# A change to a kernel

A Trainium2 kernel in raw Bass. Each change is traced through the code before it is run; then its result is given, and at the end why.

## The inputs

The reference program's inputs, by name, type and shape:

~~~text
x: float32 [64, 64, 128]
ctx_1024: float32 [64, 64, 128]
mask_Bx1x1xS2_bf1: bool [64, 1, 1, 64]
g_xattn: float32 [2]
g_ffn: float32 [2]
L0_xattn_Wq: float32 [128, 128]
L0_xattn_bq: float32 [128]
L0_xattn_Wqa: float32 [128, 16]
L0_xattn_bqa: float32 [16]
L0_xattn_Wk: float32 [128, 128]
L0_xattn_bk: float32 [128]
L0_xattn_Wka: float32 [128, 16]
L0_xattn_bka: float32 [16]
L0_xattn_Wv: float32 [128, 128]
L0_xattn_bv: float32 [128]
L0_xattn_Wt: float32 [128, 128]
L0_xattn_bt: float32 [128]
L0_xattn_Wp: float32 [128, 128]
L0_xattn_bp: float32 [128]
L0_ffn_W_router: float32 [128, 8]
L0_ffn_b_router: float32 [8]
L0_ffn_W1: float32 [8, 128, 512]
L0_ffn_b1: float32 [8, 512]
L0_ffn_W2: float32 [8, 512, 128]
L0_ffn_b2: float32 [8, 128]
L1_xattn_Wq: float32 [128, 128]
L1_xattn_Wk: float32 [128, 128]
L1_xattn_Wv: float32 [128, 128]
L1_xattn_Wo: float32 [128, 128]
L1_ffn_router_w: float32 [8, 128]
L1_ffn_w1: float32 [8, 128, 512]
L1_ffn_w2: float32 [8, 512, 128]
~~~

## The kernel

This version passes the check below. Parts that the changes do not touch are left out, as marked.

~~~python
from contextlib import ExitStack
import concourse.bass as bass
from concourse import mybir
ALU = mybir.AluOpType
ACT = mybir.ActivationFunctionType
F32 = mybir.dt.float32
F16 = mybir.dt.float16
U32 = mybir.dt.uint32
I32 = mybir.dt.int32
U8 = mybir.dt.uint8
AX = mybir.AxisListType.X
ds = bass.ds
P = 128
D = 128
SEQ = 64
NB = 64
NTOK = NB * SEQ
NT = NTOK // P
CT_TILES = 4
CHUNK = CT_TILES * P
NC = NTOK // CHUNK
# ... lines 22 to 26 left out
E, FF, TOPK = 8, 512, 2
FC = FF // P
SLOTS = NTOK * TOPK
TILE = 256
CAP = NTOK + TILE
ROW16 = 2 * D + 4
TILES = (SLOTS // TILE + E, SLOTS // TILE)
FIX0 = E * CAP
XS_ROWS = E * CAP + E * TILE
DUMMY = SLOTS
Y_ROWS = SLOTS + 2 * E * TILE
WSCALE = 256.0
# ... lines 39 to 47 left out
HEAD0 = 5
YCOLS = 1024
XS_LEAD = 8
# ... lines 51 to 54 left out
def build(nc, A, out):
    ctx = ExitStack()
    with ctx:
        def sb(name, shape, dt=F32):
            return ctx.enter_context(nc.sbuf_tensor(name, shape, dt))
        def sem(name):
            return ctx.enter_context(nc.semaphore(name))
        xs = [nc.dram_tensor(f"xs{l}", [XS_ROWS, ROW16 // 2], U32).ap() for l in range(2)]
        ys = [nc.dram_tensor(f"ys{l}", [Y_ROWS, D], F32).ap() for l in range(2)]
        qk_dram = [nc.dram_tensor(n, [NC, QK_ROWS, HG, CHUNK], F16).ap() for n in ("q_parts", "k_parts")]
        nmax_dram = nc.dram_tensor("max_rows", [2, HG, HG, HG * CHUNK], F16).ap()
        mask_dram = nc.dram_tensor("mask_row", [NT, P], F16).ap()
        X = sb("X", [P, NT, D + E])
        XN = sb("XN", [P, NT, D])
# ... lines 69 to 78 left out
        b1 = sb("b1", [P, E * FC])
        g4 = sb("g4", [P, 4])
        gt = sb("gt", [P, 4])
        ident = sb("ident", [P, P])
        ident16 = sb("ident16", [P, P], F16)
        tri16 = sb("tri16", [P, P], F16)
        ones16 = sb("ones16", [P, P], F16)
# ... lines 86 to 107 left out
        sel16 = sb("sel16", [P, NT, E], F16)
        cum16 = sb("cum16", [P, E], F16)
# ... lines 110 to 116 left out
        pack = sb("pack", [P, 2, CT_TILES, TOPK, ROW16], F16)
        turn = sb("turn", [1, XS_LEAD])
        zrow = sb("zrow", [P, ROW16], F16)
# ... lines 120 to 140 left out
        mask16 = sb("mask16", [NT, P], F16)
        mask_bias = sb("mask_bias", [P, NT])
        w1h = sb("w1h", [P, E * FF], F16)
        w1l = sb("w1l", [P, E * FF], F16)
        w2 = sb("w2", [P, E * FF])
        WORK = int(109.5 * 1024)
        work = sb("work", [P, WORK // 4])
        def at(kb, shape, dt=F32):
            size = {F32: 4, U32: 4, F16: 2}[dt]
            n = 1
            for s in shape:
                n *= s
            a = int(kb * 256)
            assert a + n * size // 4 <= WORK // 4, (kb, shape)
            v = work[:, a:a + n * size // 4]
            if dt is not F32:
                v = v.bitcast(dt)
            names = "abcdef"[:len(shape)]
            if len(shape) > 1:
                v = v.rearrange(f"p ({' '.join(names)}) -> p {' '.join(names)}",
                                **{k: s for k, s in zip(names[1:], shape[1:])})
            return v
# ... lines 163 to 170 left out
        g32 = at(68, [NB, 32])
# ... lines 172 to 178 left out
        centre = at(89.5, [D])
        crow_lg = at(82, [E])
        crow = at(83, [D])
        qb = at(83.5, [2])
        kb16 = at(84, [H])
        btq = at(102.5, [D])
        pq = at(84.25, [NB])
        pkv = at(84.5, [NB])
        smx = at(84.75, [H])
        ssum = at(84.85, [16])
        srec = at(84.95, [16])
        uT = at(85.5, [2, CHUNK])
        w1raw = at(90, [2, FF])
        padt = at(94, [E, 2, ROW16], F16)
        b2b = at(104, [E * D])
# ... lines 194 to 199 stand in the diff
        qmask = at(0, [2, HG, HG, CHUNK], F16)
        kmask = at(77.5, [2, HG, HG, CHUNK], F16)
        oTs = at(44, [2, 4 * SEQ])
        q3 = at(32, [2, HG, CHUNK], F16)
        k3 = w2[:, 0:3 * HG * CHUNK // 2].bitcast(F16).rearrange("p (u r n) -> p u r n", u=3, r=HG)
        rmaxq = at(48, [2, CT_TILES, H])
        nmax = at(48.5, [CT_TILES * H])
        nmax16 = at(48.75, [2, CT_TILES * H], F16)
        nmaxT = at(49, [P], F16)
        orec = at(49.25, [H])
        onorm = at(49.5, [H * DH])
        oT = at(50.5, [2, P])
        v9 = at(68, [2, CT_TILES, H, 2, DH + 1])
        xnT1 = at(40, [2, CHUNK])
        q16 = [w[:, 2 * s * CHUNK:2 * (s + 1) * CHUNK].rearrange("p (h n) -> p h n", h=2)
               for w, s in ((w1l, 0), (w1l, 1), (w1h, 0), (w1h, 1), (w1h, 2), (w1h, 3), (w1l, 2), (w1l, 3))]
        k16 = at(28, [NC, 2, CHUNK], F16)
        pack_more = at(4, [2, CT_TILES, TOPK, ROW16], F16)
        w1raw1 = w2[:, 3 * HG * CHUNK // 2:3 * HG * CHUNK // 2 + 2 * FF].rearrange("p (u n) -> p u n", u=2)
        pexp = XN[:, NT // 2:NT, :].rearrange("p (u t) d -> p u (t d)", u=2)
        PS = ctx.enter_context(nc.psum_tensor("PS", [P, 8, 512], F32))
# ... lines 221 to 223 left out
        w_late = sem("w_late")
# ... lines 225 to 232 left out
        c_ps, c_done = sem("c_ps"), sem("c_done")
        soft = {k: sem(f"soft_{k}") for k in ("logits", "shifted", "exp", "weights", "wT", "blocks", "pooled",
                                              "pooled_sb", "projected", "head_prod")}
        gsem = {k: sem(f"g_{k}") for k in ("moving", "ps", "sb")}
        v_ps, u_done = sem("v_ps"), sem("u_done")
        att_ps, x1_done = sem("att_ps"), sem("x1_done")
        gates = sem("gates")
        fold_in = sem("fold_in")
        rt = [{k: sem(f"r{l}_{k}") for k in ("xn", "mask", "rank", "rank_read", "ranked", "count", "packed")}
              for l in range(2)]
        table, gap, gap_exp = (sem(f"r_{k}") for k in ("table", "gap", "exp"))
        x_plus = sem("x_plus")
        scat = [[sem(f"scat{l}_{u}") for u in range((4, 2)[l])] for l in range(2)]
        tails = sem("tails")
        zero, filled = sem("zero"), sem("filled")
# ... lines 248 to 259 stand in the diff
        x_ff = [sem(f"x_ff{l}") for l in range(2)]
        xn3, x3t_ps, x3t_sb = sem("xn3"), sem("x3t_ps"), sem("x3t_sb")
        qk_ps, qk_hi, qk_lo = sem("qk_ps"), sem("qk_hi"), sem("qk_lo")
        qk_out = [sem(f"qk_out{u}") for u in range(2)]
        mask_rows, mask_T, mask_sb, mask_out = (sem(f"mask_{k}") for k in ("rows", "T", "sb", "out"))
        blank, xnT1_read = sem("blank"), sem("xnT1_read")
        ones_in = sem("ones_in")
        qk_in = [sem(f"qk_in{u}") for u in range(2)]
        qm_in = [sem(f"qm_in{u}") for u in range(2)]
        q_blank, k_blank = sem("q_blank"), sem("k_blank")
        n_out = sem("n_out")
        n_in = sem("n_in")
        v9_ps, v9_sb = sem("v9_ps"), sem("v9_sb")
        s_ps, s_max = sem("s_ps"), sem("s_max")
        n_ready, nT_ps, nT_sb = sem("n_ready"), sem("nT_ps"), sem("nT_sb")
        st_ps, p_done = sem("st_ps"), sem("p_done")
        av_ps, av_sb, head_ps, o_norm = (sem(k) for k in ("av_ps", "av_sb", "head_ps", "o_norm"))
        oT_ps, oT_sb, o_ps, x3_done = sem("oT_ps"), sem("oT_sb"), sem("o_ps"), sem("x3_done")
        stored = sem("stored")
# ... lines 279 to 281 left out
        y_spare.append(XN[:, NT - YCOLS // D:NT, :].rearrange("p t d -> p (t d)"))
        def y_slot(l, c):
# ... lines 284 to 288 left out
            return yc[:, c % 4, :, :, :], ff["xin"][c % 4], 32 * (before[1] + rounds[1] - 1) + 16 * (c // 4 + 1)
# ... lines 290 to 292 left out
        def wait(engine, s, value):
            if not (isinstance(value, int) and value == 0):
                engine.wait_ge(s, value)
        def expert_tiles(engine, l, step):
            for q in range(XS_LEAD):
                step(0, q)
            with engine.Fori(1, TILES[l] // XS_LEAD) as i:
                for q in range(XS_LEAD):
                    step(i, q)
        def tiles(c):
            return slice(c * CT_TILES, (c + 1) * CT_TILES)
        def cols(c):
            return slice(c * CHUNK, (c + 1) * CHUNK)
        def pair(p):
            return slice(2 * p * CT_TILES, (2 * p + 2) * CT_TILES)
# ... lines 308 to 325 left out
        NL = 4
        NW = 8
        ORDER = [s_.split() for s_ in (
# ... lines 329 to 331 left out
            "keys 1/values 1/scale 0/scale 1/attend 0/attend 1/key_logits 1/add 0/split 5/add 1/route 0/values 2/scale 2/"
            "values 3/scale 3/attend 2/attend 3/logits 1 1/exp 1 1/weights 1 1/choose 0/add 2/add 3/pool 1 1/pooled 1 1/"
            "rows 0/route 1/heads 1 1/values 4/scale 4/values 5/scale 5/attend 4/attend 5/choose 1/rows 1/add 4/add 5/"
            "values 6/scale 6/values 7/scale 7/attend 6/attend 7/split 6/route 2/choose 2/add 6/add 7/rows 2/split 7/"
# ... lines 336 to 374 left out
        def _(pool):
# ... lines 376 to 393 left out
            g.affine_select(out=tri16[:], in_=tri16[:], compare_op=ALU.is_gt, fill=0.0, base=0,
                            pattern=[[1, P]], channel_multiplier=-1)
            then(g.affine_select(out=hmask[:], in_=hmask[:], compare_op=ALU.is_ge, fill=0.0, base=0,
                                 pattern=[[-DH, H]], channel_multiplier=1))
            g.affine_select(out=hmask[:], in_=hmask[:], compare_op=ALU.is_ge, fill=0.0, base=DH - 1,
                            pattern=[[DH, H]], channel_multiplier=-1)
            g.iota(expert_i[:], [[CAP, E]], base=0, channel_multiplier=0)
            g.iota(rev_i[:], [[-1, E]], base=E, channel_multiplier=0)
            g.iota(id_tok[:], [[TOPK * P, NT], [1, TOPK]], base=0, channel_multiplier=TOPK)
            g.iota(id_pad[:], [[TILE, 2 * E], [P, 2]], base=DUMMY, channel_multiplier=1)
            g.iota(pos_i[:], [[P, 80]], base=0, channel_multiplier=0)
            g.iota(lane_i[:], [[1, 1]], base=0, channel_multiplier=1)
            then(g.iota(eidx_i[:, 1, 0:TILES[1]], [[1, E], [0, TILES[1] // E]], base=0, channel_multiplier=0))
            g.tensor_copy(expert_row[:], expert_i[:])
            g.tensor_copy(rev[:], rev_i[:])
            g.tensor_copy(pos128[:], pos_i[:])
# ... lines 410 to 416 stand in the diff
            pool.wait_ge(consts, 2)
            for e in range(2):
                g.dma_start(w1raw[:, e, :], A["w1_0"][e]).then_inc(w1_in[0][e], 16)
            g.dma_start(xs[0][FIX0:FIX0 + E * TILE, :].rearrange("(s u p) n -> p s u n", u=2, p=P),
                        padt.bitcast(U32)).then_inc(spare, 16)
            pool.wait_ge(spare, 16)
            g.tensor_copy(pid[:, :, :, D:D + 1], id_pad[:, 0:E, :].unsqueeze(3)).then_inc(consts, 1)
            def scatter(l, c, parts=range(CT_TILES), terms=range(TOPK)):
                pool.wait_ge(pack_lo, l * NC + c + 1)
                if 1 in terms:
                    pool.wait_ge(rt[l]["packed"], c + 1)
                pool.wait_ge(rt[l]["ranked"], group_of(l, c) + 1)
                for s in parts:
                    for k in terms:
                        T = c * CT_TILES + s
# ... lines 432 to 434 left out
            def experts(l):
                def step(i, q):
                    pool.wait_ge(ff["yrow"][q % 2], (i + before[l]) * (XS_LEAD // 2) + q // 2 + 1)
                    g.tensor_tensor(turn[:, q:q + 1], lane[0:1, :], lane[0:1, :], ALU.mult).then_inc(ff["turn"][0], 1)
                    for u in range(2):
                        g.indirect_dma_start(
                            ys[l], bass.IndirectOffsetOnAxis(xin[:, q, u, :].bitcast(U32)[:, D:D + 1], 0),
                            yrow[:, q, u, :], None).then_inc(ff["stored"][q], 16)
# ... lines 443 to 475 left out
            for q in range(HEAD0):
# ... lines 477 to 480 left out
            for q in range(HEAD0, HEAD):
                head_gathered(q)
            experts(1)
        def load_rows(sp, l, i_tile, q):
            for u in range(2):
                r = sp.value_load(rows_i[0:1, ds(i_tile * 2 + u, 1)], min_val=0, max_val=XS_ROWS - P)
                sp.dma_start(xin[:, q, u, :].bitcast(U32), xs[l][ds(r, P), :]).then_inc(ff["xin"][q], 16)
# ... lines 488 to 493 left out
        def _(sp):
            def parts_store(which, c, parts16, s_):
                for third, part in enumerate(QK_PARTS[which]):
                    rows = qk_dram[which][c, third * 32:(third + 1) * 32]
                    sp.dma_start(rows.rearrange("i r n -> (i r) n"), parts16[:, part, :]).then_inc(s_, 16)
# ... lines 499 to 510 left out
            sp.dma_start(b1[:], A["b1"]).then_inc(w_late, 16)
            sp.dma_start(b2b, A["b2"].partition_broadcast(P)).then_inc(w_late, 16)
            sp.dma_start(mask_u8[:], A["mask"]).then_inc(w_late, 16)
            sp.dma_start(w2[:].rearrange("p (e c d) -> p e c d", e=E, c=FC),
                         A["w2_0"].rearrange("e (c p) d -> p e c d", p=P)).then_inc(w_late, 16)
# ... lines 516 to 525 left out
            for e in range(E):
                r = sp.value_load(tail_i[0:1, e:e + 1], min_val=0, max_val=XS_ROWS - TILE)
                sp.dma_start(xs[0][ds(r, TILE), :].rearrange("(u p) n -> p u n", p=P), padt[:, e, :, :].bitcast(U32)).then_inc(tails, 16)
# ... lines 529 to 532 left out
            def experts(l):
                def step(i, q):
                    wait(sp, ff["stored"][q], (i + before[l]) * STORED)
                    load_rows(sp, l, i * XS_LEAD + q, q)
                for q in range(0 if l == 0 else HEAD, XS_LEAD):
                    step(0, q)
                with sp.Fori(1, rounds[l]) as i:
                    for q in range(XS_LEAD):
# ... lines 541 to 544 left out
                for q in range(XS_LEAD):
                    sp.wait_ge(ff["stored"][q], STORED * (before[l] + rounds[l]))
# ... lines 547 to 601 left out
            for c in range(NC):
# ... lines 603 to 608 left out
                elif c == 3:
# ... lines 610 to 621 left out
            sp.dma_start(w2[:].rearrange("p (e c d) -> p e c d", e=E, c=FC),
                         A["w2_1"].rearrange("e (c p) d -> p e c d", p=P)).then_inc(w2_in, 16)
# ... lines 624 to 632 left out
            sp.wait_ge(stored, 16 * NC)
        @block.tensor
        def _(pe):
            t = nc.tensor
            def mm(o, lhsT, rhs, start=True, stop=True):
                return t.matmul(o, lhsT, rhs, start=start, stop=stop, skip_group_check=True)
# ... lines 639 to 641 left out
            mm(PS[:, 4, 0:H], wqT, wa[:, 0, :])
            mm(PS[:, 4, D:2 * D], wtT, wp)
            mm(PS[:, 4, 2 * D:3 * D], wqT, wp)
            mm(PS[:, 5, 0:D], btq, wp)
            mm(PS[:, 5, 2 * D:2 * D + 2 * E], centre, wr[:].rearrange("p l e -> p (l e)"))
            mm(PS[:, 5, D:D + 1], wa32[:, 0, :, :].rearrange("p j h -> p (j h)"), bcol[:, 0:1]).then_inc(fold_ps, 1)
            def q_logits(c):
# ... lines 649 to 651 left out
                mm(PS[j:j + 32, 6 + c // 4, :], wqqa, xnT[:, cols(c)]).then_inc(soft["logits"], 1)
            def load(c):
# ... lines 654 to 656 left out
                for s in range(CT_TILES):
                    ins = t.transpose(PS[:, XT_BANK[c], s * P:(s + 1) * P], XN[:, c * CT_TILES + s, :], ident[:])
# ... lines 659 to 671 left out
            def fold_router():
                pe.wait_ge(gates, 2)
                for i, l in enumerate((0, 0, 0, 1)):
                    ins = mm(PS[:, 4, i * E:(i + 1) * E], foldT[:, i, :], wrc[:, l, :])
# ... lines 676 to 685 left out
            def pool_(r, a):
                src, w = ((XN, wq), (ctx_tok, wk))[r]
# ... lines 688 to 692 left out
                for T in range(a * NT // 2, (a + 1) * NT // 2):
                    ins = mm(PF[:, 1024 + T * 32:1024 + (T + 1) * 32], src[:, T, :],
# ... lines 695 to 697 left out
                mm(PS[:, 4 + a, :], w, xp[:, a * 512:(a + 1) * 512]).then_inc(soft["projected"], 1)
            def keys(a):
                pe.wait_ge(gsem["moving"], a + 1)
                mm(PS[:, 2 + a, :], wkT, gp.rearrange("p b h -> p (b h)")[:, a * 512:(a + 1) * 512])
                pqv = pq.rearrange("p (a j b) -> p a j b", a=2, j=4)
                for j in range(4):
                    ins = mm(PS[32 * j:32 * j + 32, a, 0:CB], wka_bk, pqv[:, a, j, :])
                ins.then_inc(gsem["ps"], 1)
            def key_logits(a):
                pe.wait_ge(gsem["sb"], a + 1)
                for b in range(a * NB // 2, (a + 1) * NB // 2):
                    c, bb = b // CB, b % CB
                    j = 32 * (c % 4)
                    ins = mm(PS[j:j + 32, 6 + a, bb * SEQ:(bb + 1) * SEQ], g32[:, b, :], ctT[:, b * SEQ:(b + 1) * SEQ])
                ins.then_inc(soft["logits"], 1)
            def values(c):
# ... lines 714 to 716 left out
                mm(PS[:, V_BANK[c], :], wv, ctT[:, cols(c)]).then_inc(v_ps, 1)
            def attended(c):
# ... lines 719 to 724 left out
                for s in range(CT_TILES):
                    o = attended_ps(c)[:, s // 2, s % 2, :]
                    T = c * CT_TILES + s
                    mm(o, uT[:, c % 2, s * P:(s + 1) * P], wtp, stop=False)
                    ins = mm(o, xnT[:, T * P:(T + 1) * P], wqp, start=False)
                ins.then_inc(att_ps, 1)
            def route_rank(l, p):
# ... lines 732 to 737 left out
                mm(o, ones16[:], bc(cum16[:], 1, n), stop=False)
                for back in range(1, n):
                    mm(o[:, back:n, :], ones16[:], sel[:, 0:n - back, :], start=False, stop=False)
                mm(o, tri16[:], sel, start=False).then_inc(rt[l]["rank"], 1)
            def route_total(l):
                pe.wait_ge(rt[l]["count"], GROUPS[l])
                mm(PS[:, BANK_RANK[l], TOTAL0:TOTAL0 + E], ones16[:], cum16[:]).then_inc(rt[l]["rank"], 1)
            def key_parts(c):
# ... lines 746 to 748 left out
                mm(PS[:, BANK_K[c % 2], :], wk1T, ctT[:, cols(c)]).then_inc(qk_ps, 1)
            for step, m, n in ORDER:
                if step == "load":
                    load(m)
                elif step == "table":
                    route_total(0)
                elif step == "keyparts":
                    key_parts(2 * m)
                    key_parts(2 * m + 1)
                elif step == "weights":
                    weights_transposed(m, n)
                elif step == "pool":
                    pool_(m, n)
                elif step == "keys":
                    keys(m)
                elif step == "key_logits":
                    key_logits(m)
                elif step == "fold":
                    (fold_transposed, fold_router)[m]()
                elif step == "choose":
                    route_rank(0, m)
                elif step == "values":
                    values(m)
                elif step == "attend":
                    attended(m)
# ... lines 774 to 781 stand in the diff
                    if l == 1 and q < HEAD and isinstance(i, int) and i == 0:
                        pe.wait_ge(head_in[q][0], head_in[q][1] + 32)
                    else:
                        pe.wait_ge(f["xin"][q], (i + i0) * 32 + (0 if l == 1 and q < HEAD else 32))
                    wait(pe, f["xT_sb"][v], m)
                    o = PS[:, v, 0:TILE].bitcast(F16).rearrange("p (h u n) -> p h u n", h=2, u=2)
                    for u in range(2):
                        for h in range(2):
                            ins = t.transpose(o[:, h, u, :], xin[:, q, u, h * D:(h + 1) * D], ident16[:])
                    ins.then_inc(f["xT"][v], 1)
                def up(i, q, e):
                    v, m = q % 2, (i + i0) * (XS_LEAD // 2) + q // 2
                    pe.wait_ge(f["xT_sb"][v], m + 1)
                    wait(pe, f["hid"][v], m)
                    for c in range(FC):
                        o = PF[:, (2 + 2 * v) * 512 + c * TILE:(2 + 2 * v) * 512 + (c + 1) * TILE]
                        for k, (w, h) in enumerate(((w1h, 0), (w1h, 1), (w1l, 0))):
# ... lines 799 to 811 stand in the diff
                def round_(i, first, last):
                    for q in range(XS_LEAD):
                        late = first and l == 1 and q == HEAD0 - 1
                        if q < XS_LEAD - 1:
                            if not late:
                                gather(i, q + 1)
                        elif not last:
                            gather(i + 1, 0)
                        up(i, q, expert(i * XS_LEAD + q))
                        if q >= 1:
                            down(i, q - 1, expert(i * XS_LEAD + q - 1))
                        elif not first:
                            down(i - 1, XS_LEAD - 1, expert(i * XS_LEAD - 1))
                        if late:
                            gather(i, q + 1)
                n = TILES[l] // XS_LEAD
# ... lines 828 to 832 left out
                down(n - 1, XS_LEAD - 1, expert(TILES[l] - 1))
# ... lines 834 to 836 left out
            def query_transposed(c):
# ... lines 838 to 840 left out
                for s in range(CT_TILES):
                    ins = t.transpose(PS[:, BANK_X3[c % 2], s * P:(s + 1) * P], XN[:, c * CT_TILES + s, :], ident[:])
                ins.then_inc(x3t_ps, 1)
            def query_projected(c):
# ... lines 845 to 847 left out
                mm(PS[:, BANK_Q[c % 2], :], wq1T, xnT1[:, c % 2, :]).then_inc(qk_ps, 1)
                for s in range(CT_TILES):
                    T = c * CT_TILES + s
                    ins = mm(PS[:, BANK_LG, T * E:(T + 1) * E], xnT1[:, c % 2, s * P:(s + 1) * P], wrc[:, 1, :])
# ... lines 852 to 860 left out
            def scores(T):
# ... lines 862 to 866 left out
                for b in range(2):
                    q_ = slice(s * P + b * SEQ, s * P + (b + 1) * SEQ)
                    for r in range(HG):
                        ins = mm(PF[b * SEQ:(b + 1) * SEQ, r * 256:(r + 1) * 256], q3[0:97, c % 2, r, q_],
                                 kmask[0:97, c % 2, :, r, q_])
                ins.then_inc(s_ps, 1)
            def scores_by_key(T):
# ... lines 874 to 879 left out
                for b in range(2):
                    q_ = slice(s * P + b * SEQ, s * P + (b + 1) * SEQ)
                    for r in range(HG):
                        ins = mm(PF[b * SEQ:(b + 1) * SEQ, 1024 + r * 256:1024 + (r + 1) * 256],
                                 k3[0:104, c % 3, r, q_], qmask[0:104, c % 2, :, r, q_])
                ins.then_inc(st_ps, 1)
            def weigh(T):
# ... lines 887 to 894 left out
                for r in range(HG):
                    for j in range(HG):
                        h = r * HG + j
                        ins = mm(WEIGHTED_PS[32 * j:32 * j + VB, r * SEQ:(r + 1) * SEQ],
# ... lines 899 to 901 left out
            def heads_by_query(T):
# ... lines 903 to 905 left out
                for r in range(HG):
                    for b in range(2):
                        o = HEADS_PS[b * SEQ:(b + 1) * SEQ, r * HG * (DH + 1):(r + 1) * HG * (DH + 1)]
                        ins = mm(o.rearrange("p (j n) -> p j n", j=HG), oTs[:, T % 2, r * SEQ:(r + 1) * SEQ],
# ... lines 910 to 917 left out
            def project_heads(T):
# ... lines 919 to 921 left out
                mm(PS[:, 6, 0:DE], oT[:, T % 2, :], wox[:]).then_inc(o_ps, 1)
            for g in range(G0, G1):
                if 0 <= g < NT:
                    if g == 0:
                        pe.wait_ge(qk_lo, 2 * NC)
                        pe.wait_ge(zero, 1)
                        mm(WEIGHTED_PS, zrow[:, 0:P], zrow[:, 0:HG * SEQ])
# ... lines 929 to 942 left out
                if k is not None:
# ... lines 944 to 947 left out
                    t.transpose(PS[:, 7, 0:P // 2].bitcast(F16), nmax16.rearrange("p k n -> p (k n)"), ident16[:])\
                        .then_inc(nT_ps, 1)
                k = chunk_at(g, -2)
                if k is not None:
                    pe.wait_ge(nT_sb, k + 1)
                    for s in range(CT_TILES):
                        T = k * CT_TILES + s
                        ins = mm(PS[:, 7, s * D:(s + 1) * D], ctT[:, T * P:(T + 1) * P], wv1T)
# ... lines 956 to 962 left out
        def _(act):
            a = nc.scalar
            act.wait_ge(w_in, 16 * NW)
            a.activation(gt[:], g4[:], ACT.Tanh).then_inc(gates, 1)
            def load(c):
                act.wait_ge(xt_ps, c + 1)
                a.activation(xnT[:, cols(c)], PS[:, XT_BANK[c], :], ACT.Copy).then_inc(xt_done, 1)
                act.wait_ge(c_ps, c + 1)
                a.activation(ctT[:, cols(c)], PS[:, CT_BANK[c], :], ACT.Copy).then_inc(c_done, 1)
            def fold_copied():
                act.wait_ge(fold_ps, 2)
                a.activation(foldT.rearrange("p i d -> p (i d)"), PS[:, 4, :], ACT.Copy).then_inc(gates, 1)
            def route_high(l, c):
# ... lines 976 to 978 left out
                a.activation(pack_of(l, c)[:, :, 0, 0:D], XN[:, slots(l, c), :], ACT.Copy).then_inc(pack_hi, 1)
            def route_copy(l, c):
                act.wait_ge(pack_lo, l * NC + c + 1)
                a.activation(pack_of(l, c)[:, :, 1, 0:2 * D], pack_of(l, c)[:, :, 0, 0:2 * D], ACT.Copy).then_inc(rt[l]["packed"], 1)
# ... lines 983 to 985 left out
            for step, m, n in ORDER:
                half = slice(n * 512, (n + 1) * 512)
                if step == "load":
                    load(m)
                elif step == "exp":
                    act.wait_ge(soft["shifted"], 2 * m + n + 1)
                    a.activation(se[:, half], sl[:, half], ACT.Exp, scale=float(DH) ** -0.5).then_inc(soft["exp"], 1)
                elif step == "pooled":
                    act.wait_ge(soft["pooled"], 2 * m + n + 1)
                    a.activation(xp[:, half], PS[:, 2 + n, :], ACT.Copy).then_inc(soft["pooled_sb"], 1)
                elif step == "keys":
                    act.wait_ge(gsem["ps"], m + 1)
                    act.wait_ge(consts, 2)
                    a.activation(g32[:, m * NB // 2:(m + 1) * NB // 2, 0:H], PS[:, 2 + m, :].rearrange("p (b h) -> p b h", h=H),
                                 ACT.Copy).then_inc(gsem["sb"], 1)
                elif step == "fold" and m == 0:
                    fold_copied()
                elif step == "keyparts":
                    for c in (2 * m, 2 * m + 1):
                        act.wait_ge(qk_ps, c + 1)
                        act.wait_ge(soft["head_prod"], 4)
                        a.activation(k16[:, c, 0, :], PS[:, BANK_K[c % 2], :], ACT.Copy).then_inc(qk_hi, 1)
                elif step == "choose":
                    route_exp(0, m)
                    for c in (2 * m, 2 * m + 1):
                        route_high(0, c)
                elif step == "rows":
                    for c in (2 * m, 2 * m + 1):
# ... lines 1014 to 1025 stand in the diff
                        for c in range(FC):
                            ins = a.activation(hid[:, v, c, :], PF[:, b * 512 + c * TILE:b * 512 + (c + 1) * TILE],
                                               ACT.Relu, bias=b1[:, ds(e * FC + c, 1)], scale=1 / WSCALE)
                    else:
# ... lines 1030 to 1035 stand in the diff
            a.activation(mask_bias[:], PS[:, 4, 0:NT], ACT.Copy).then_inc(mask_sb, 1)
            act.wait_ge(ff["stored"][XS_LEAD - 1], STORED * rounds[0])
            def blanked(m, s_):
                a.activation(m.rearrange("p j r n -> p (j r n)").rearrange("p (m n) -> p m n", n=2 * D),
                             bc(zrow[:, 0:2 * D], 1, HG * HG * CHUNK // (2 * D)), ACT.Copy).then_inc(s_, 1)
            for u in range(2):
                act.wait_ge(qk_out[u], PART_STORES * (NC // 2))
            for u in range(2):
                blanked(qmask[:, u, :, :, :], q_blank)
            for p in range(NP):
                for c in (2 * p, 2 * p + 1):
                    act.wait_ge(x3t_ps, c + 1)
                    if c >= 2:
                        act.wait_ge(xnT1_read, c - 1)
                    a.activation(xnT1[:, c % 2, :], PS[:, BANK_X3[c % 2], :], ACT.Copy).then_inc(x3t_sb, 1)
                for c in (2 * p, 2 * p + 1):
                    act.wait_ge(qk_ps, NC + c + 1)
                    a.activation(q16[c][:, 0, :], PS[:, BANK_Q[c % 2], :], ACT.Copy, scale=QK_SCALE[0])\
                        .then_inc(qk_hi, 1)
            act.wait_ge(mask_sb, 1)
            for g in range(G0, G1):
# ... lines 1057 to 1063 left out
                if 0 <= T < NT:
# ... lines 1065 to 1067 left out
                    a.activation(oTs[:, T % 2, :], WEIGHTED_PS, ACT.Copy).then_inc(av_sb, 1)
                T = g - 3
                if 0 <= T < NT:
# ... lines 1071 to 1073 left out
                    a.activation(oT[:, T % 2, :], TURNED_PS, ACT.Copy).then_inc(oT_sb, 1)
                k = chunk_at(g, 3 - LEAD)
                if k is not None:
# ... lines 1077 to 1079 left out
                    a.activation(nmaxT, PS[:, 7, 0:P // 2].bitcast(F16), ACT.Copy).then_inc(nT_sb, 1)
# ... lines 1081 to 1085 left out
                if k is not None:
# ... lines 1087 to 1090 left out
                    for hb in range(2):
                        ph = slice(hb * 64, hb * 64 + 64)
                        ins = a.activation(v9[ph, k % 2, :, :, hb, 0:DH].rearrange("p s h d -> p (s h) d"),
                                           PS[ph, 7, :].rearrange("p (n d) -> p n d", d=DH), ACT.Copy)
# ... lines 1095 to 1106 left out
            for c in range(NC):
                act.wait_ge(x_ff[1], c + 1)
                act.dma_start(out_rows[:, tiles(c), :], X[:, tiles(c), 0:D]).then_inc(stored, 16)
        @block.vector
        def _(dve):
# ... lines 1112 to 1117 left out
            def tt(o, x, y, op):
                return v_.tensor_tensor(o, x, y, op)
# ... lines 1120 to 1137 left out
            def norm_rows(t, slot, done):
                for s in range(t.stop - t.start):
                    T = t.start + s
                    ins = v_.tensor_scalar(XN[:, slot + s, :], X[:, T, 0:D], mv[:, T, 0:1], rstd[:, T:T + 1],
                                           ALU.subtract, ALU.mult)
# ... lines 1143 to 1148 left out
            def split_w1(l, raw, e):
                dve.wait_ge(w1_in[l][e % 2], 16 * (e // 2 + 1))
                o = slice(e * FF, (e + 1) * FF)
                link(v_.tensor_scalar(w1h[:, o], raw[:, e % 2, :], WSCALE, None, ALU.mult))
                v_.scalar_tensor_tensor(out=w1l[:, o], in0=raw[:, e % 2, :], scalar=WSCALE, in1=w1h[:, o],
                                        op0=ALU.mult, op1=ALU.subtract).then_inc(w1_lo[l], 1)
            def load(c):
                if c % 2:
                    return
                dve.wait_ge(x_in[c], 32)
                dve.wait_ge(x_in[c + 1], 32)
                norm(pair(c // 2), pair(c // 2).start, xn_done)
                if c == 0:
                    dve.wait_ge(w_in, 16 * NW)
                    dve.wait_ge(consts, 1)
                    v_.tensor_copy(wa32[:, :, :, 0:H], bc(wa[:], 2, 4)).then_inc(fold_in, 1)
                    v_.tensor_scalar(centre, ident[:], 1 / D, None, ALU.subtract)
# ... lines 1166 to 1171 stand in the diff
                    v_.tensor_copy(wrc[:].rearrange("p l e -> p (l e)"), PS[:, 5, 2 * D:2 * D + 2 * E])
                    v_.tensor_scalar(wka_bk, wa32[:, 1, 0, :], bcol[:, 1:2], None, ALU.mult)
                    link(tt(crow, PS[:, 5, 0:D], bpb[:], ALU.add))
                    v_.tensor_scalar(crow, crow, gt[:, 0:1], None, ALU.mult)
                    tt(qb[:, 0:1], PS[:, 5, D:D + 1], bacol[:, 0:1], ALU.add).then_inc(fold_in, 1)
            def fold_logits():
                dve.wait_ge(fold_ps, 3)
                link(v_.memset(wtp[:, DE:DEE], 0.0))
                v_.tensor_copy(wqp[:, DE:DEE], wrc[:, 0, :])
                v_.tensor_copy(wtp[:, D:DE], PS[:, 4, 0:E])
                v_.tensor_copy(wqp[:, D:DE], PS[:, 4, E:2 * E])
                v_.tensor_copy(wox[:, 0:D], wo1T)
                v_.tensor_copy(wox[:, D:DE], PS[:, 4, 3 * E:4 * E])
                v_.tensor_copy(crow_lg, PS[:, 4, 2 * E:3 * E]).then_inc(fold_in, 1)
            def shift(r, a):
                half = slice(a * 512, (a + 1) * 512)
                g3 = sl[:, half].rearrange("p (g l) -> p g l", l=SEQ)
                mx = smx[:, a * CB:(a + 1) * CB]
                if r == 0:
                    dve.wait_ge(soft["logits"], 4 * (a + 1))
                    dve.wait_ge(fold_in, 3)
                    link(v_.tensor_scalar(sl[:, half], PS[:, 6 + a, :], qb[:, 0:1], None, ALU.add))
# ... lines 1194 to 1198 left out
                tt(g3, g3, bc(mx, 2, SEQ), ALU.subtract).then_inc(soft["shifted"], 1)
            def weights(r, a):
                e3 = se[:, a * 512:(a + 1) * 512].rearrange("p (g l) -> p g l", l=SEQ)
                g_ = slice(a * CB, (a + 1) * CB)
# ... lines 1203 to 1206 left out
            def weight_blocks(r, a):
                dve.wait_ge(soft["wT"], 2 * r + a + 1)
                dve.wait_ge(consts, 2)
                for hb in range(2):
                    ph = slice(hb * 64, hb * 64 + 64)
# ... lines 1212 to 1215 left out
            def heads(r, a):
                dst, bias = ((pq, bcol[:, 0:1]), (pkv, bcol[:, 1:2]))[r]
                b_ = slice(a * NB // 2, (a + 1) * NB // 2)
# ... lines 1219 to 1255 left out
            def route_choose(l, p):
# ... lines 1257 to 1267 left out
                tt(wdif[:, t], rmax[:, 2, t], rmax[:, 0, t], ALU.subtract).then_inc(gap, 1)
# ... lines 1269 to 1285 left out
            def route_pack(l, c):
# ... lines 1287 to 1290 left out
                tt(pk[:, :, 0, D:2 * D], XN[:, slots(l, c), :], pk[:, :, 0, 0:D], ALU.subtract)\
                    .then_inc(pack_lo, 1)
            def route_weights(l, p):
# ... lines 1294 to 1297 left out
                g_ = gt[:, 2 + l:3 + l]
                v_.tensor_scalar(wgt[:, t, 0], wden[:, t], g_, None, ALU.mult)
                link(v_.scalar_tensor_tensor(out=wgt[:, t, 1], in0=wden[:, t], scalar=g_, in1=wexp[:, t], op0=ALU.mult, op1=ALU.mult))
            def route_table(l):
# ... lines 1302 to 1304 left out
                if l == 0:
                    link(v_.tensor_scalar(cnt_s[:], cnt[:], float(TILE - 1), None, ALU.add))
# ... lines 1307 to 1328 left out
                else:
# ... lines 1330 to 1334 left out
                    link(tt(alt, alt, row, ALU.subtract))
# ... lines 1336 to 1347 left out
            for step, m, a in ORDER:
                if step == "load":
                    load(m)
                elif step == "logits":
                    shift(m, a)
                elif step == "weights":
                    weights(m, a)
                elif step == "pool":
                    weight_blocks(m, a)
                elif step == "heads":
                    heads(m, a)
                elif step == "keys":
                    key_bias(m)
                elif step == "split":
                    split_w1(0, w1raw, m)
                elif step == "fold" and m == 1:
                    fold_logits()
                elif step == "table":
                    route_table(0)
                elif step == "route":
                    norm_scale(pair(m))
                elif step == "keyparts":
                    for c in (2 * m, 2 * m + 1):
                        dve.wait_ge(qk_hi, c + 1)
                        tt(k16[:, c, 1, :], PS[:, BANK_K[c % 2], :], k16[:, c, 0, :], ALU.subtract)\
                            .then_inc(qk_lo, 1)
                elif step == "choose":
# ... lines 1375 to 1377 left out
                elif step == "rows":
# ... lines 1379 to 1382 left out
                elif step == "scale":
                    scaled_values(m)
                elif step == "add":
                    residual(m)
            def parts_of_projection(c):
                dve.wait_ge(qk_hi, NC + c + 1)
                v_.scalar_tensor_tensor(out=q16[c][:, 1, :], in0=PS[:, BANK_Q[c % 2], :],
                                        scalar=QK_SCALE[0], in1=q16[c][:, 0, :],
                                        op0=ALU.mult, op1=ALU.subtract).then_inc(qk_lo, 1)
            def experts(l):
                f, i0 = ff, before[l]
                def parts(i, q):
                    v, m = q % 2, (i + i0) * (XS_LEAD // 2) + q // 2
                    dve.wait_ge(f["xT"][v], m + 1)
                    wait(dve, f["up"][v], m)
                    v_.tensor_copy(xgT[:, v, :, :].rearrange("p h n -> p (h n)"), PS[:, v, 0:TILE].bitcast(F16))\
                        .then_inc(f["xT_sb"][v], 1)
                def result(i, q):
# ... lines 1401 to 1407 stand in the diff
                        e = dve.value_load(eidx_i[0:1, l, ds(i * XS_LEAD + q, 1)], min_val=0, max_val=E - 1)
                        tt(yrow[:, q, :, :], y, bc(b2b[:, ds(e * D, D)], 1, 2), ALU.add).then_inc(f["biased"][0], 1)
                        dve.wait_ge(f["biased"][0], i * XS_LEAD + q + 1)
                        y = yrow[:, q, :, :]
                    for u in range(2):
# ... lines 1413 to 1435 stand in the diff
                if l == 0:
                    dve.wait_ge(y_sum, c + 1)
                else:
                    dve.wait_ge(s_, value)
# ... lines 1440 to 1445 stand in the diff
            v_.memset(kmask[:, 1, :, :, :], 0.0).then_inc(k_blank, 1)
            dve.wait_ge(w_late, 16 * NL)
            link(v_.tensor_copy(mask_f[:], mask_u8[:]))
            v_.tensor_scalar(mask16[:], mask_f[:], -1.0, -MASKED, ALU.add, ALU.mult)
            link(v_.tensor_scalar(mask_f[:], mask_f[:], -1.0, None, ALU.add))
            v_.tensor_scalar(mask_f[:], mask_f[:], BIG, None, ALU.mult).then_inc(mask_rows, 1)
            v_.tensor_scalar(wox[:], wox[:], gt[:, 1:2], None, ALU.mult)
            link(v_.memset(cum16[:], 0.0))
            link(v_.memset(v9, 0.0))
            for hb in range(2):
                ins = v_.memset(v9[hb * 64:hb * 64 + 64, :, :, :, hb, DH:DH + 1].rearrange("p u s h n -> p (u s h) n"), 1.0)
            ins.then_inc(blank, 1)
            for p in range(NP):
                for c in (2 * p, 2 * p + 1):
                    combine(0, c)
# ... lines 1461 to 1465 left out
            for g in range(G0, G1):
# ... lines 1467 to 1485 left out
                if 0 <= T < NT:
# ... lines 1487 to 1490 left out
                    if s == CT_TILES - 1:
# ... lines 1492 to 1498 left out
                        tt(nmax16[:, 1, :], nmax, nmax16[:, 0, :], ALU.subtract).then_inc(n_ready, 1)
                for k in route_at("norm", g):
                    dve.wait_ge(x3_done, group(1, k).stop)
                    norm_scale(group(1, k))
                    route_lg(1, k)
                for k in route_at("choose", g):
                    route_choose(1, k)
                for k in route_at("normed", g):
                    route_rows_normed(1, k)
                for k in route_at("rows", g):
                    route_rows(1, k)
                    route_weights(1, k)
                for c in route_at("pack", g):
                    route_pack(1, c)
                k = chunk_at(g, 3)
                if k == 0:
                    for c in range(NC):
                        dve.wait_ge(q_out[c], Q_STORED)
# ... lines 1517 to 1522 stand in the diff
_OUT = ((NB, SEQ, D), "float32")
def kernel(**inputs):
    import numpy as np
    import concourse.bacc as bacc
    from concourse.bass_utils import run_bass_kernel_spmd
    v = {k: np.ascontiguousarray(a) for k, a in inputs.items()}
    col = lambda a: a.reshape(D, 1)
    def by_group(a):
        z = np.zeros((4, 32), a.dtype)
        z[:, :H] = a
        return z.reshape(P, 1)
    def by_lane(w):
        return w.reshape(D, HG, HG, DH).transpose(0, 3, 2, 1).reshape(D, D)
    wo = v["L1_xattn_Wo"].T
    arrays = {
# ... lines 1538 to 1548 left out
        "b1": v["L0_ffn_b1"].reshape(E, FC, P).transpose(2, 0, 1).reshape(P, E * FC),
# ... lines 1550 to 1562 left out
~~~

## The check

Each version is built for the chip and then run in the instruction-level simulator with its race detector on. The run must end, and the outputs must be finite and agree with the reference within bounds. A version can fail by a data race, a semaphore race, a deadlock, NaN or inf, wrong values, a read of memory that it has not written, or a refusal by the build. The simulator fills memory that was never written with NaN and refuses most reads of bytes that still belong to an earlier tile.

## Change 1, to the kernel above

~~~diff
--- before.py
+++ after.py
@@ -194,6 +194,9 @@
         xin = at(0, [XS_LEAD, 2, ROW16], F16)
         xgT = at(8.25, [2, 2, TILE], F16)
         hid = at(10.25, [2, FC, TILE])
+        hid_hi = at(48, [2, FC, TILE], F16)
+        hid_lo = at(68, [2, FC, TILE], F16)
+        w2_parts = XN[:].rearrange("p t d -> p (t d)").bitcast(F16)
         yrow = at(18.5, [XS_LEAD, 2, D])
         yc = at(44, [4, CT_TILES, TOPK, D])
         fixs = at(104, [7, ROW16], F16)
@@ -248,12 +251,12 @@
         spare = sem("spare")
         fix_read, fix_kept = sem("fix_read"), sem("fix_kept")
         w1_in = [[sem(f"w1_in{l}_{u}") for u in range(2)] for l in range(2)]
-        w2_in = sem("w2_in")
+        w2_in, w2_hi, w2_lo = sem("w2_in"), sem("w2_hi"), sem("w2_lo")
         pack_hi, pack_lo = sem("pack_hi"), sem("pack_lo")
         w1_lo = [sem(f"w1_lo{l}") for l in range(2)]
         ff = {k: [sem(f"f_{k}{u}") for u in range(n)] for k, n in
               (("xin", XS_LEAD), ("xT", 2), ("xT_sb", 2), ("up", 2), ("hid", 2), ("y", 2), ("yrow", 2), ("turn", 1),
-               ("stored", XS_LEAD), ("biased", 1))}
+               ("stored", XS_LEAD), ("biased", 1), ("hi", 1), ("lo", 1))}
         rounds = [TILES[l] // XS_LEAD for l in range(2)]
         before = [0, rounds[0]]
         y_sum = sem("y_sum")
@@ -410,7 +413,7 @@
             g.tensor_copy(lane[:], lane_i[:]).then_inc(consts, 1)
             g.memset(zrow[:], 0.0).then_inc(zero, 1)
             g.memset(w2blk, 0.0)
-            g.memset(g32, 0.0)
+            g.memset(g32, 0.0).then_inc(ff["turn"][0], XS_LEAD)
             then(g.memset(padt, 0.0))
             pid = padt.bitcast(U32)
             g.tensor_copy(pid[:, :, :, D:D + 1], id_pad[:, E:2 * E, :].unsqueeze(3)).then_inc(consts, 1)
@@ -774,8 +777,6 @@
             def experts(l):
                 f, i0 = ff, before[l]
                 pe.wait_ge(w1_lo[l], E)
-                if l == 1:
-                    pe.wait_ge(w2_in, 16)
                 pe.wait_ge(table, l + 1)
                 def gather(i, q):
                     v, m = q % 2, (i + i0) * (XS_LEAD // 2) + q // 2
@@ -799,13 +800,21 @@
                             ins = mm(o, w[:, ds(e * FF + c * P, P)], xgT[:, v, h, :], start=k == 0, stop=k == 2)
                     ins.then_inc(f["up"][v], 1)
                 def down(i, q, e):
-                    v, m = q % 2, (i + i0) * (XS_LEAD // 2) + q // 2
-                    pe.wait_ge(f["hid"][v], m + 1)
+                    v, m, tile = q % 2, (i + i0) * (XS_LEAD // 2) + q // 2, (i + i0) * XS_LEAD + q
+                    if q == 0 and isinstance(i, int) and i == 0:
+                        pe.wait_ge(w2_lo, (l + 1) * E)
+                    pe.wait_ge(f["hi"][0], tile + 1)
                     wait(pe, f["yrow"][v], m)
                     for u in range(2):
                         for c in range(FC):
-                            ins = mm(PS[:, 6 + v, u * D:(u + 1) * D], hid[:, v, c, u * P:(u + 1) * P],
-                                     w2[:, ds(e * FF + c * D, D)], start=c == 0, stop=c == FC - 1)
+                            for part in range(2):
+                                mm(PS[:, 6 + v, u * D:(u + 1) * D], hid_hi[:, v, c, u * P:(u + 1) * P],
+                                   w2_parts[:, ds(e * 2 * FF + part * FF + c * D, D)], start=c + part == 0, stop=False)
+                    pe.wait_ge(f["lo"][0], tile + 1)
+                    for u in range(2):
+                        for c in range(FC):
+                            ins = mm(PS[:, 6 + v, u * D:(u + 1) * D], hid_lo[:, v, c, u * P:(u + 1) * P],
+                                     w2_parts[:, ds(e * 2 * FF + c * D, D)], start=False, stop=c == FC - 1)
                     ins.then_inc(f["y"][v], 1)
                 def expert(tile):
                     return pe.value_load(eidx_i[0:1, l, ds(tile, 1)], min_val=0, max_val=E - 1)
@@ -1014,12 +1023,19 @@
                         route_copy(0, c)
             def experts(l):
                 f, i0 = ff, before[l]
+                act.wait_ge(w_late, 16 * NL)
+                act.wait_ge(pack_lo, (l + 1) * NC)
+                if l == 1:
+                    act.wait_ge(w2_in, 16)
+                for e in range(E):
+                    a.activation(w2_parts[:, e * 2 * FF:e * 2 * FF + FF], w2[:, e * FF:(e + 1) * FF], ACT.Copy,
+                                 scale=WSCALE).then_inc(w2_hi, 1)
                 act.wait_ge(table, l + 1)
-                act.wait_ge(w_late, 16 * NL)
                 def step(i, q):
-                    v, m = q % 2, (i + i0) * (XS_LEAD // 2) + q // 2
+                    v, m, tile = q % 2, (i + i0) * (XS_LEAD // 2) + q // 2, (i + i0) * XS_LEAD + q
                     act.wait_ge(f["up"][v], m + 1)
-                    wait(act, f["y"][v], m)
+                    if not isinstance(i, int) or tile >= 2:
+                        act.wait_ge(f["lo"][0], tile - 1)
                     b = 2 + 2 * v
                     if l == 0:
                         e = act.value_load(eidx_i[0:1, l, ds(i * XS_LEAD + q, 1)], min_val=0, max_val=E - 1)
@@ -1030,6 +1046,9 @@
                         ins = a.activation(hid[:, v, :, :].rearrange("p c n -> p (c n)"), banks(b, 1024),
                                            ACT.Gelu, scale=1 / WSCALE)
                     ins.then_inc(f["hid"][v], 1)
+                    act.wait_ge(f["hid"][v], m + 1)
+                    wait(act, f["y"][v], m)
+                    a.activation(hid_hi[:, v, :, :], hid[:, v, :, :], ACT.Copy).then_inc(f["hi"][0], 1)
                 expert_tiles(act, l, step)
             experts(0)
             act.wait_ge(mask_T, 1)
@@ -1166,6 +1185,7 @@
                     tt(btq, bcol[:, 0:1].broadcast_to([P, D]), bcol[:, 3:4].broadcast_to([P, D]), ALU.add).then_inc(fold_in, 1)
                     dve.wait_ge(fold_ps, 1)
                     dve.wait_ge(gates, 1)
+                    v_.tensor_scalar(gt[:, 2:4], gt[:, 2:4], 1 / WSCALE, None, ALU.mult)
                     v_.tensor_copy(wqqa[:, 0:H], PS[:, 4, 0:H])
                     v_.tensor_scalar(wtp[:, 0:D], PS[:, 4, D:2 * D], gt[:, 0:1], None, ALU.mult)
                     v_.tensor_scalar(wqp[:, 0:D], PS[:, 4, 2 * D:3 * D], gt[:, 0:1], None, ALU.mult)
@@ -1401,7 +1421,7 @@
                     v, m = q % 2, (i + i0) * (XS_LEAD // 2) + q // 2
                     dve.wait_ge(f["y"][v], m + 1)
                     if not (isinstance(i, int) and i + i0 == 0):
-                        dve.wait_ge(f["turn"][0], (i + i0 - 1) * XS_LEAD + q + 1)
+                        dve.wait_ge(f["turn"][0], (i + i0) * XS_LEAD + q + 1)
                         dve.wait_ge(f["stored"][q], (i + i0) * STORED)
                     y = PS[:, 6 + v, 0:2 * D].rearrange("p (u d) -> p u d", u=2)
                     if l == 0:
@@ -1413,23 +1433,40 @@
                         w = xin[:, q, u, :].bitcast(F32)[:, D + 1:D + 2]
                         ins = v_.tensor_scalar(yrow[:, q, u, :], y[:, u, :], w, None, ALU.mult)
                     ins.then_inc(f["yrow"][v], 1)
+                def low(i, q):
+                    v, m = q % 2, (i + i0) * (XS_LEAD // 2) + q // 2
+                    dve.wait_ge(f["hi"][0], (i + i0) * XS_LEAD + q + 1)
+                    wait(dve, f["y"][v], m)
+                    tt(hid_lo[:, v, :, :], hid[:, v, :, :], hid_hi[:, v, :, :], ALU.subtract).then_inc(f["lo"][0], 1)
                 def round_(i, first, last):
                     for q in range(XS_LEAD):
+                        if q >= 2:
+                            result(i, q - 2)
+                        elif not first:
+                            result(i - 1, XS_LEAD + q - 2)
                         if q < XS_LEAD - 1:
                             parts(i, q + 1)
                         elif not last:
                             parts(i + 1, 0)
                         if q >= 1:
-                            result(i, q - 1)
+                            low(i, q - 1)
                         elif not first:
-                            result(i - 1, XS_LEAD - 1)
+                            low(i - 1, XS_LEAD - 1)
                 rounds_ = TILES[l] // XS_LEAD
                 parts(0, 0)
                 round_(0, True, False)
                 with dve.Fori(1, rounds_ - 1) as i:
                     round_(i, False, False)
                 round_(rounds_ - 1, False, True)
+                result(rounds_ - 1, XS_LEAD - 2)
+                low(rounds_ - 1, XS_LEAD - 1)
                 result(rounds_ - 1, XS_LEAD - 1)
+            def split_w2(l):
+                for e in range(E):
+                    hi, lo = (w2_parts[:, (2 * e + part) * FF:(2 * e + part + 1) * FF] for part in range(2))
+                    dve.wait_ge(w2_hi, l * E + e + 1)
+                    v_.scalar_tensor_tensor(out=lo, in0=w2[:, e * FF:(e + 1) * FF], scalar=WSCALE, in1=hi,
+                                            op0=ALU.mult, op1=ALU.subtract).then_inc(w2_lo, 1)
             def combine(l, c):
                 rows, s_, value = y_slot(l, c)
                 x = X[:, tiles(c), 0:D]
@@ -1440,6 +1477,9 @@
                     link(tt(x, x, rows[:, :, 1, :], ALU.add))
                 tt(x, x, rows[:, :, 0, :], ALU.add).then_inc(x_ff[l], 1)
             dve.wait_ge(x1_done, NC)
+            dve.wait_ge(w_late, 16 * NL)
+            split_w2(0)
+            v_.tensor_scalar(b2b, b2b, WSCALE, None, ALU.mult)
             v_.memset(kmask[:, 0, :, :, :], 0.0).then_inc(k_blank, 1)
             experts(0)
             dve.wait_ge(tails, 16 * E)
@@ -1517,6 +1557,7 @@
                 if k is not None:
                     split_w1(1, w1raw1, k)
             route_table(1)
+            split_w2(1)
             experts(1)
             for c in range(NC):
                 combine(1, c)
~~~

### Trace

1. Hunks in order.
- Buffers: `hid_hi` at 48 KiB, `hid_lo` at 68 KiB, and `w2_parts`, a float16 view of `XN`.
- Semaphores: `w2_hi`, `w2_lo`, `ff["hi"]`, `ff["lo"]`.
- Pool: the `g32` memset adds `XS_LEAD` to `turn`.
- PE: the `w2_in` wait goes; `down` waits `w2_lo`, `hi`, `yrow`, then `lo`, and runs three products per chunk into bank 6+v.
- ACT: fills the high half of `w2_parts` from `w2`; each step waits `lo`, writes `hid`, waits its own `hid`, waits `y`, writes `hid_hi`.
- DVE: `gt[:, 2:4]` is divided by WSCALE; the `turn` wait rises by 8; `low` is added; `result` moves from q-1 to q-2; `split_w2` is added; `b2b` is scaled.

2. Sizes. `hid_hi` and `hid_lo` are 2·4·256·2 = 4096 bytes each, so 48..52 and 68..72 KiB. `XN` is 32·128·4 = 16 KiB, or 8192 float16 values; `w2_parts` uses 8 experts · 2 · 512 = 8192. It fits exactly. Expert 7, part 1, chunk 3 ends at 7·1024+512+384+128 = 8192.

3. Who else holds those bytes? `yc` at 44 with 16 KiB covers 48..52. The SP queue waits for every `stored` value at the end of `experts(l)`, and each stored row follows its `down`, so `hid_hi` has been read by then. `g32` and `v9` share 68..72; `v9` is cleared on DVE after `experts(0)`. The last PE reader of `v9` before `experts(1)` stands in left-out lines and is not judged. For `XN`, `act.wait_ge(pack_lo, (l + 1) * NC)` orders the packing reads ahead of the overwrite. `y_spare` over `XN` is loaded only after the stores.

4. Scaling. The weights carry 256 and `gt[:, 2:4]` carries 1/256; `wgt` takes its factor from `gt[:, 2 + l:3 + l]`. The layer 0 bias is added to y before the weight, and `b2b` is multiplied by 256 to match. hid_hi·(hi+lo) + hid_lo·hi gives the product to a small error. `start=c + part == 0` is true once for each u. The second u's start clears the written-bits of the whole bank; then the `hid_lo` matmuls for u=0 come with start=False.

5. Does that clear lose u=0? The Trainium skill's PSUM page says `first_mm` clears the bits of the whole 2 KiB bank on the written quadrants, and a later matmul without it overwrites where the bit is clear. The sequence in bank 6+v is: u=0 start, seven adds; u=1 start at columns 128..255, which clears the bits of columns 0..127 too; seven adds. Then `hid_lo` for u=0, c=0, `start=False`, meets clear bits at columns 0..127 and overwrites the partial sum; c=1..3 add to that. So y[:, 0, :] would hold only the low-half product. The old code finished u=0 before u=1 started and needed no bits afterwards. This is a real fault in values: half of every tile's rows come out nearly zero. It is finite, and is seen only if the run reaches a comparison.

6. `turn`. The memset adds 8, then each step adds 1. The wait for tile 8 was 1 and is now 9, which is 8 plus one turn. Both kinds of increment come from the Pool queue, and the meaning is unchanged. The skill speaks of compute semaphores going up by 1; whether the builder refuses 8 is not shown.

7. Steady schedule. At index q PE does gather(q+1), up(q), down(q-1); DVE does result(q-2), parts(q+1), low(q-1).
- Can down(q-1) get its `lo`? low(q-1) follows parts(q+1), which needs gather(q+1), issued earlier in the same PE index.
- low(q-1) needs `hi` of q-1, which needs up(q-1) and `y` from down(q-3).
- result(q-2) needs down(q-2) from the PE index before.
- ACT for tile t waits `lo` >= t-1, that is low(t-2).

By hand in layer 0: tile 0 needs no `lo`; tile 2 waits `lo` >= 1. At a round boundary DVE does result(i-1, 6), parts(i, 1), low(i-1, 7), and PE does gather(i, 1), up(i, 0), down(i-1, 7); this agrees. At the end come result 6, low 7, result 7, against down 6, down 7. Layer 0 advances.

8. Does the order hold in the irregular round? PE has `late = first and l == 1 and q == HEAD0 - 1`, and HEAD0 = 5, so q = 4 in the first round of layer 1. There `if not late: gather(i, q + 1)` is skipped; PE goes to up(0, 4), then down(0, 3), and only then `if late: gather(i, q + 1)`, which is gather(0, 5).

9. DVE at q = 4 of the same round has no such case. It runs `result(i, q - 2)` = result(0, 2), whose down(0, 2) was issued at PE q = 3. Next is `parts(i, q + 1)` = parts(0, 5), with `dve.wait_ge(f["xT"][v], m + 1)`, v = 1, m = 4·i0 + 2. On xT[1] layer 1 has given two increments, from gather 1 and gather 3; the value is 4·i0 + 2 and the wait asks for 4·i0 + 3. Only gather(0, 5) supplies it. `low(i, q - 1)` = low(0, 3) stands behind that wait.

10. PE in down(0, 3) has `hi` for tile 3 and `yrow` from result(0, 1), done at DVE q = 3. After the first products it meets `pe.wait_ge(f["lo"][0], tile + 1)`, with tile = 8·i0 + 3, so 8·i0 + 4. `low` has run for q = 0, 1, 2 only, giving 8·i0 + 3. PE waits for low(0, 3), DVE waits for gather(0, 5), and gather(0, 5) is behind down(0, 3) on PE. The cycle is closed. Formerly down(0, 3) waited only for ACT's `hid` and an older `yrow`, so the late gather was harmless.

11. Can another increment break it? `lo` is incremented only in `low`, and `xT` only in `gather`. The call of `round_` on PE is left out, but `first` exists to mark the opening round. ACT at tile 5 waits for up(5) and supplies neither value.

12. Remaining places. `split_w2(1)` precedes `experts(1)` on DVE and waits `w2_hi`, which ACT gives after `pack_lo` 2·NC and `w2_in`; no cycle appears. ACT's own waits cover `hid` before `hid_hi`. The operands are SBUF to SBUF, with float16 on both matmul sides, so they are legal.

13. Weighing. The cycle in layer 1's first round holds on every schedule and stops the run before an output is compared. The cleared bits of step 5 would give wrong values, but that shows only in a finished run. Left-out readers of `v9` and the increment of 8 are smaller doubts. The forecast is a deadlock.

Verdict before the run: it deadlocks (chance of passing: 2 in 100).

### Result

The version deadlocked.

~~~text
DeadlockException: Deadlock detected!
simulate(): machine quiescent with 22 timeline(s) still parked — deadlock:
  Core 0: PE waits for DVE, DVE waits for PE.
  The program has branches, so an instruction said to be still to come may never run.
  Core 0: PE is stuck at I-9174 (Matmult, kernel.py:641): f_lo0 (Sem210) is 43 and must be >= 44. DVE I-16526 (TensorTensor, kernel.py:1138) would add 1, but comes 3 instructions aft
~~~

## Trying a fix

Steps 8 to 10 found it: i0 is 5, so f_lo0 at 43 against 44 is tile 43, q = 3 of layer 1's first round. DVE must run low(0, 3) before parts(0, 5), leaving PE's late gather alone. Step 5's cleared bits need each half finished before the next start.

~~~diff
--- before.py
+++ after.py
@@ -811,6 +811,6 @@
                                 mm(PS[:, 6 + v, u * D:(u + 1) * D], hid_hi[:, v, c, u * P:(u + 1) * P],
                                    w2_parts[:, ds(e * 2 * FF + part * FF + c * D, D)], start=c + part == 0, stop=False)
-                    pe.wait_ge(f["lo"][0], tile + 1)
-                    for u in range(2):
+                        if u == 0:
+                            pe.wait_ge(f["lo"][0], tile + 1)
                         for c in range(FC):
                             ins = mm(PS[:, 6 + v, u * D:(u + 1) * D], hid_lo[:, v, c, u * P:(u + 1) * P],
@@ -1445,9 +1445,12 @@
                         elif not first:
                             result(i - 1, XS_LEAD + q - 2)
+                        late = first and l == 1 and q == HEAD0 - 1
+                        if late:
+                            low(i, q - 1)
                         if q < XS_LEAD - 1:
                             parts(i, q + 1)
                         elif not last:
                             parts(i + 1, 0)
-                        if q >= 1:
+                        if q >= 1 and not late:
                             low(i, q - 1)
                         elif not first:
~~~

low(0, 3) needs only tile 3's hi and the y of down(0, 1), both earlier, so lo reaches 44 and PE goes on to gather(0, 5), which releases parts(0, 5). Counts per tile are unchanged. Each u now receives its hid_lo products before the next start clears the bank's bits. The wait inside down comes earlier but closes no new cycle. What remains is a race or value error in left-out lines that the deadlock hid. Chance of passing: 85 in 100.

The patched version passed the check.

The pass confirms that the cycle is gone and that outputs agree; the patched version was not run on a chip. The `low` hunk cures the deadlock. The PSUM hunk cures step 5's fault by the rule, but no run tested it alone or showed its wrong values. It also puts u = 1's `hid_hi` products behind the `lo` wait; they read no `hid_lo`, and stand there only because u = 1 still begins with its own start.

## Why change 1 failed

A wait whose only supplier stands behind another wait, with that one's supplier behind the first, ends no schedule well; the rule comes from the code's program order. The Trainium skill's TensorE page has only LDWEIGHTS pulled ahead, and VectorE run strict FIFO, so a chip would hang too (not run).

The trace in hindsight. The forecast of a deadlock was right, and steps 8 to 10 decided it.

The message's count shows that layer 0 finished its 40 `low` calls, as step 7 argued, and the build accepted the increment of 8 doubted in step 6. Steps 3 and 11 rest partly on left-out lines (`v9` readers, `y_spare`, PE's call of `round_`), and step 3 passes over printed holders too: `rmaxq` to `oT` from 48 KiB, and `pexp` in `XN`. The patched version's pass found no fault there.

Step 5's fault stands by the zero-region rule, but the deadlock came before any output was compared, so no run showed it. Its "nearly zero" fits y in the bank; layer 0 adds `b2b` to y, so there the rows would be left with little but the weighted bias.

To carry over. When a new semaphore wait goes into a pipelined step, replay each special-cased round on both engines, since a gather moved behind that step may supply a wait in front of the new increment. When accumulation groups share a PSUM bank and a 32-partition quadrant, check that no group adds again after another group's start.
